# Causal masking of the attention score blocks, and the handoff of probabilities between the scalar, Pool and tensor engines

A Trainium2 kernel in raw Bass, reviewed for correctness before it was run.

## The reference

~~~python
import numpy as np
import jax
import jax.numpy as jnp
def _softmax(x, axis=-1):
    return jax.nn.softmax(x, axis=axis)
def _gelu(x):
    return jax.nn.gelu(x, approximate=True)
def _silu(x):
    return jax.nn.silu(x)
def _sigmoid(x):
    return jax.nn.sigmoid(x)
def _layernorm(x, axis=-1, eps=1e-05):
    m = jnp.mean(x, axis=axis, keepdims=True)
    v = jnp.var(x, axis=axis, keepdims=True)
    return (x - m) / jnp.sqrt(v + eps)
def _scatter_add(tgt, idx, src, axis=0):
    return tgt.at[idx].add(src)
def _segment_sum(src, seg, n):
    return jax.ops.segment_sum(src, seg, n)
kernel_name = 'mk_prb_d1_jaxref_r8_8be2cf'
def setup_inputs(seed: int=0):
    np.random.seed(seed)
    _w = jnp.asarray
    def _L0_attn_setup():
        import jax, jax.numpy as jnp
        import numpy as np
        N_EMBD = 128
        N_HEAD = 16
        HEAD_DIM = N_EMBD // N_HEAD
        KV_RANK = 32
        Q_RANK = 64
        ROPE_DIM = 32
        B, T = (2, 256)
        EPS = 1e-06
        def _rope_tables(T, dim):
            inv_freq = 1.0 / 10000.0 ** (np.arange(0, dim, 2, dtype=np.float32) / dim)
            t = np.arange(T, dtype=np.float32)
            freqs = np.outer(t, inv_freq)
            emb = np.concatenate([freqs, freqs], -1)
            return (jnp.asarray(np.cos(emb)), jnp.asarray(np.sin(emb)))
        def _apply_rope(x, cos, sin):
            d2 = x.shape[-1] // 2
            x1, x2 = (x[..., :d2], x[..., d2:])
            rot = jnp.concatenate([-x2, x1], axis=-1)
            return x * cos[None, None, :, :] + rot * sin[None, None, :, :]
        key = jax.random.key(seed)
        ks = jax.random.split(key, 10)
        def w(k, fan_in, fan_out):
            return jax.random.normal(k, (fan_in, fan_out), dtype=jnp.float32) * fan_in ** (-0.5)
        return {'x': jax.random.normal(ks[0], (B, T, N_EMBD), dtype=jnp.float32), 'W_kv': w(ks[1], N_EMBD, KV_RANK), 'g_kv': jnp.ones((KV_RANK,), dtype=jnp.float32), 'W_kdec': w(ks[2], KV_RANK, N_HEAD * HEAD_DIM), 'W_vdec': w(ks[3], KV_RANK, N_HEAD * HEAD_DIM), 'W_q': w(ks[4], N_EMBD, Q_RANK), 'W_qdec': w(ks[5], Q_RANK, N_HEAD * HEAD_DIM), 'W_krope': w(ks[6], N_EMBD, N_HEAD * ROPE_DIM), 'W_qrope': w(ks[7], Q_RANK, N_HEAD * ROPE_DIM), 'W_o': w(ks[8], N_HEAD * HEAD_DIM, N_EMBD)}
    _L0_attn_in = _L0_attn_setup()
    def _L0_ffn_setup():
        import jax, jax.numpy as jnp
        import numpy as np
        B, S, H = (2, 256, 128)
        F = 512
        E = 8
        TOP_K = 2
        SHARED_SCALE = 0.1
        EPS = 1e-09
        def _moe_forward(x3, Wg, W1, b1, W2, b2, Ws1, bs1, Ws2, bs2):
            b, s, h = x3.shape
            x = x3.reshape(-1, h)
            T = x.shape[0]
            logits = x @ Wg
            probs = jax.nn.softmax(logits, axis=-1)
            vals, idx = jax.lax.top_k(probs, TOP_K)
            weights = vals / (jnp.sum(vals, axis=-1, keepdims=True) + EPS)
            cw = jnp.zeros((T, E), dtype=x.dtype).at[jnp.arange(T)[:, None], idx].set(weights)
            hpre = jnp.einsum('th,ehf->tef', x, W1) + b1
            act = jax.nn.silu(hpre)
            y = jnp.einsum('tef,efh->teh', act, W2) + b2
            out = jnp.einsum('te,teh->th', cw, y)
            shared = jax.nn.silu(x @ Ws1 + bs1) @ Ws2 + bs2
            out = out + SHARED_SCALE * shared
            return out.reshape(b, s, h)
        key = jax.random.key(seed)
        ks = jax.random.split(key, 10)
        sc = 0.02
        return {'hidden_states': jax.random.normal(ks[0], (B, S, H), dtype=jnp.float32), 'Wg': jax.random.normal(ks[1], (H, E), dtype=jnp.float32) * sc, 'W1': jax.random.normal(ks[2], (E, H, F), dtype=jnp.float32) * sc, 'b1': jnp.zeros((E, F), dtype=jnp.float32), 'W2': jax.random.normal(ks[3], (E, F, H), dtype=jnp.float32) * sc, 'b2': jnp.zeros((E, H), dtype=jnp.float32), 'Ws1': jax.random.normal(ks[4], (H, F), dtype=jnp.float32) * sc, 'bs1': jnp.zeros((F,), dtype=jnp.float32), 'Ws2': jax.random.normal(ks[5], (F, H), dtype=jnp.float32) * sc, 'bs2': jnp.zeros((H,), dtype=jnp.float32)}
    _L0_ffn_in = _L0_ffn_setup()
    _d = {'L0_attn_x': _L0_attn_in['x'], 'L0_attn_W_kv': _L0_attn_in['W_kv'], 'L0_attn_g_kv': _L0_attn_in['g_kv'], 'L0_attn_W_kdec': _L0_attn_in['W_kdec'], 'L0_attn_W_vdec': _L0_attn_in['W_vdec'], 'L0_attn_W_q': _L0_attn_in['W_q'], 'L0_attn_W_qdec': _L0_attn_in['W_qdec'], 'L0_attn_W_krope': _L0_attn_in['W_krope'], 'L0_attn_W_qrope': _L0_attn_in['W_qrope'], 'L0_attn_W_o': _L0_attn_in['W_o'], 'L0_ffn_Wg': _L0_ffn_in['Wg'], 'L0_ffn_W1': _L0_ffn_in['W1'], 'L0_ffn_b1': _L0_ffn_in['b1'], 'L0_ffn_W2': _L0_ffn_in['W2'], 'L0_ffn_b2': _L0_ffn_in['b2'], 'L0_ffn_Ws1': _L0_ffn_in['Ws1'], 'L0_ffn_bs1': _L0_ffn_in['bs1'], 'L0_ffn_Ws2': _L0_ffn_in['Ws2'], 'L0_ffn_bs2': _L0_ffn_in['bs2']}
    _x0 = _d['L0_attn_x']
    _d['L0_attn_x'] = jax.random.normal(jax.random.fold_in(jax.random.key(seed), 1), (16, 256, 128), dtype=_x0.dtype)
    del _x0
    return _d
def reference(L0_attn_x, L0_attn_W_kv, L0_attn_g_kv, L0_attn_W_kdec, L0_attn_W_vdec, L0_attn_W_q, L0_attn_W_qdec, L0_attn_W_krope, L0_attn_W_qrope, L0_attn_W_o, L0_ffn_Wg, L0_ffn_W1, L0_ffn_b1, L0_ffn_W2, L0_ffn_b2, L0_ffn_Ws1, L0_ffn_bs1, L0_ffn_Ws2, L0_ffn_bs2):
    def _L0_attn_ref(x, W_kv, g_kv, W_kdec, W_vdec, W_q, W_qdec, W_krope, W_qrope, W_o):
        import jax, jax.numpy as jnp
        import numpy as np
        N_EMBD = 128
        N_HEAD = 16
        HEAD_DIM = N_EMBD // N_HEAD
        KV_RANK = 32
        Q_RANK = 64
        ROPE_DIM = 32
        B, T = (2, 256)
        EPS = 1e-06
        def _rope_tables(T, dim):
            inv_freq = 1.0 / 10000.0 ** (np.arange(0, dim, 2, dtype=np.float32) / dim)
            t = np.arange(T, dtype=np.float32)
            freqs = np.outer(t, inv_freq)
            emb = np.concatenate([freqs, freqs], -1)
            return (jnp.asarray(np.cos(emb)), jnp.asarray(np.sin(emb)))
        def _apply_rope(x, cos, sin):
            d2 = x.shape[-1] // 2
            x1, x2 = (x[..., :d2], x[..., d2:])
            rot = jnp.concatenate([-x2, x1], axis=-1)
            return x * cos[None, None, :, :] + rot * sin[None, None, :, :]
        Bx, Tx, C = x.shape
        kv_c = x @ W_kv
        kv_c = kv_c * jax.lax.rsqrt(jnp.mean(kv_c * kv_c, axis=-1, keepdims=True) + EPS) * g_kv
        q_c = x @ W_q
        def heads(y, d):
            return y.reshape(Bx, Tx, N_HEAD, d).transpose(0, 2, 1, 3)
        k_content = heads(kv_c @ W_kdec, HEAD_DIM)
        v = heads(kv_c @ W_vdec, HEAD_DIM)
        q_content = heads(q_c @ W_qdec, HEAD_DIM)
        k_rope = heads(x @ W_krope, ROPE_DIM)
        q_rope = heads(q_c @ W_qrope, ROPE_DIM)
        cos, sin = _rope_tables(Tx, ROPE_DIM)
        q_rope = _apply_rope(q_rope, cos, sin)
        k_rope = _apply_rope(k_rope, cos, sin)
        q = jnp.concatenate([q_content, q_rope], axis=-1)
        k = jnp.concatenate([k_content, k_rope], axis=-1)
        scale = 1.0 / jnp.sqrt(jnp.float32(q.shape[-1]))
        scores = jnp.einsum('bhqd,bhkd->bhqk', q, k) * scale
        causal = jnp.tril(jnp.ones((Tx, Tx), dtype=bool))
        scores = jnp.where(causal[None, None], scores, jnp.float32(-jnp.inf))
        attn = jax.nn.softmax(scores, axis=-1)
        out = jnp.einsum('bhqk,bhkd->bhqd', attn, v)
        out = out.transpose(0, 2, 1, 3).reshape(Bx, Tx, N_HEAD * HEAD_DIM)
        return out @ W_o
    def _L0_ffn_ref(hidden_states, Wg, W1, b1, W2, b2, Ws1, bs1, Ws2, bs2):
        import jax, jax.numpy as jnp
        import numpy as np
        B, S, H = (2, 256, 128)
        F = 512
        E = 8
        TOP_K = 2
        SHARED_SCALE = 0.1
        EPS = 1e-09
        def _moe_forward(x3, Wg, W1, b1, W2, b2, Ws1, bs1, Ws2, bs2):
            b, s, h = x3.shape
            x = x3.reshape(-1, h)
            T = x.shape[0]
            logits = x @ Wg
            probs = jax.nn.softmax(logits, axis=-1)
            vals, idx = jax.lax.top_k(probs, TOP_K)
            weights = vals / (jnp.sum(vals, axis=-1, keepdims=True) + EPS)
            cw = jnp.zeros((T, E), dtype=x.dtype).at[jnp.arange(T)[:, None], idx].set(weights)
            hpre = jnp.einsum('th,ehf->tef', x, W1) + b1
            act = jax.nn.silu(hpre)
            y = jnp.einsum('tef,efh->teh', act, W2) + b2
            out = jnp.einsum('te,teh->th', cw, y)
            shared = jax.nn.silu(x @ Ws1 + bs1) @ Ws2 + bs2
            out = out + SHARED_SCALE * shared
            return out.reshape(b, s, h)
        return _moe_forward(hidden_states, Wg, W1, b1, W2, b2, Ws1, bs1, Ws2, bs2)
    x = L0_attn_x
    xn = _layernorm(x, axis=-1)
    x = x + _L0_attn_ref(xn, L0_attn_W_kv, L0_attn_g_kv, L0_attn_W_kdec, L0_attn_W_vdec, L0_attn_W_q, L0_attn_W_qdec, L0_attn_W_krope, L0_attn_W_qrope, L0_attn_W_o) + _L0_ffn_ref(xn, L0_ffn_Wg, L0_ffn_W1, L0_ffn_b1, L0_ffn_W2, L0_ffn_b2, L0_ffn_Ws1, L0_ffn_bs1, L0_ffn_Ws2, L0_ffn_bs2)
    return x
_drawn_inputs = setup_inputs
def setup_inputs(seed=0):
    import zlib
    import numpy as np
    out = dict(_drawn_inputs(seed))
    spreads = {'L0_attn_g_kv': (1.0, 0.2),
     'L0_ffn_b1': (0.0, 0.504),
     'L0_ffn_b2': (0.0, 0.1),
     'L0_ffn_bs1': (0.0, 0.8),
     'L0_ffn_bs2': (0.0, 0.8)}
    factors = {'L0_ffn_Ws1': 8.0, 'L0_ffn_Ws2': 8.0}
    for name, (base, spread) in spreads.items():
        noise = np.random.default_rng([zlib.crc32(name.encode()), seed]).standard_normal(out[name].shape)
        drawn = base * np.exp(spread * noise) if base else spread * noise
        out[name] = jnp.asarray(drawn.astype(out[name].dtype))
    for name, factor in factors.items():
        out[name] = (out[name] * factor).astype(out[name].dtype)
    return out
~~~

## The kernel before

This version passed the check below.

Parts that the change does not touch are left out, as marked.

~~~python
from contextlib import ExitStack
import concourse.bass as bass
from concourse import mybir
F32 = mybir.dt.float32
F32R = mybir.dt.float32r
BF16 = mybir.dt.bfloat16
ALU = mybir.AluOpType
ACT = mybir.ActivationFunctionType
AX = mybir.AxisListType
P = 128
B, T, C = 16, 256, 128
NT = T // P
TILES = B * NT
H, DC, DR = 16, 8, 32
D = DC + DR
HD = H * DC
RKV, RQ = 32, 64
E, F = 8, 512
FC = F // P
NE = E + 1
SCALE = float(D) ** -0.5
NEG = -1.0e30
KQ = 3 * D
KK = KQ + 2
GH = H // 2
GW = GH * DC
SMW = RKV + RQ + E
DIAG = P + DC
LN_EPS, RMS_EPS, TOP_EPS = 1e-5, 1e-6, 1e-9
SMALL_STEPS, ROT_STEPS = 13, 2 * (4 + 2)
INIT = 1 + NT * 2 + NT + 5
STEPS = H
SHIFT = 3
PV_LAG = 2
UNITS_AT = {
# ... lines 36 to 42 left out
UNITS = [u for s in sorted(UNITS_AT) for u in UNITS_AT[s]]
MT_STEP = 1
PROJ_AT = {1: ("q", 0), 3: ("q", 1), 5: ("k", 0), 7: ("k", 1)}
ROT_AT = {2: ("q", 0), 4: ("q", 1), 6: ("k", 0), 8: ("k", 1)}
HIGH_AT = {3: ("q", 0), 5: ("q", 1), 6: ("k", 0), 9: ("k", 1)}
XN_STEP, NORM_STEP, XT_STEP, SM_STEP, QK_STEP = 8, 6, 9, 11, 15
BY_DVE = (("t", 0, "q", 0), ("t", 0, "q", 4), ("t", 1, "k", 4), ("t", 1, "q", 4))
INV_STEP = 8
WO_STEP = 9
B_UNITS = len(UNITS) + 1
B_FREES = len(UNITS) // 2
PROJ_UNITS = 4 * NT
# ... lines 55 to 79 left out
def build(nc, x, W_kv, g_kv, W_kdec, W_vdec, W_q, W_qdec, W_krope, W_qrope, W_o,
# ... lines 81 to 83 left out
    parts_d = nc.dram_tensor("xn_parts", (P, 2, B * T), F32R).ap()
    with ExitStack() as ctx:
        def sb(name, shape, dt):
            return ctx.enter_context(nc.sbuf_tensor(name, shape, dt))
        def sem(name):
            return ctx.enter_context(nc.semaphore(name))
        xres = sb("xres", [P, TILES, C], F32)
        lg = sb("lg", [P, TILES, E], F32)
        with ExitStack() as raw:
            w2 = raw.enter_context(nc.sbuf_tensor("w2", [P, NE, FC, C], F32))
            w1raw = raw.enter_context(nc.sbuf_tensor("w1raw", [P, E, F], F32))
        w2lo = sb("w2lo", [P, NE, FC, C], F32R)
        w2hi = sb("w2hi", [P, E, FC, C], F32R)
        bias1 = sb("bias1", [P, NE * FC], F32)
        b2x = sb("b2x", [2 * NE, C], F32)
        wo = sb("wo", [HD, C], F32)
        wsm = sb("wsm", [P, 2 * P], F32R)
        wkr = sb("wkr", [P, 2, H * DR], F32R)
        wqa = sb("wqa", [2 * RQ, H, D], F32R)
        wqb = sb("wqb", [2 * RQ, H, D], F32R)
        wkv = sb("wkv", [3 * RKV, 2 * HD], F32R)
        ident = sb("ident", [P, P], F32)
        identr = sb("identr", [P, P], F32R)
        identb = sb("identb", [P, P], BF16)
        mask_qk = sb("mask_qk", [P, P], BF16)
        cosx = sb("cosx", [P, NT, D], F32)
        sins = sb("sins", [P, NT, DR], F32)
        QK = sb("QK", [P, 2, 2, H, T], F32R)
        stk = {(s, j): sb(f"stk_{s}{j}", [P, H, KQ if s == "q" else KK], F32R)
               for s in "qk" for j in range(NT)}
        vpad = sb("vpad", [P, NT * H * P + P], F32)
        vraw = sb("vraw", [P, 2, NT, HD], F32)
        prob = sb("prob", [P, 4, 3 * P], F32)
        r = {s: sb(f"rot_{s}", [P, H, D], F32) for s in "qk"}
        t2 = sb("t2", [P, H, DR], F32)
        st6 = sb("st6", [P, NT, 6], F32)
        mv = sb("mv", [P, NT, 2], F32)
        rstd = sb("rstd", [P, NT], F32)
        mhalf = sb("mhalf", [P, NT], F32)
        unit = sb("unit", [P, H], F32)
        pace = sb("pace", [P, 1], F32)
        pace_pool = sb("pace_pool", [P, 1], F32)
        xn = sb("xn", [P, NT, C], F32)
        xhl = sb("xhl", [P, 2, 2, T], F32R)
        smt = sb("smt", [P, NT, SMW], F32)
        sq = sb("sq", [P, NT, RKV], F32)
        ss = sb("ss", [P, NT], F32)
        rs = sb("rs", [P, NT], F32)
        qs = sb("qs", [P, NT, 2, RQ], F32R)
        ks = sb("ks", [P, NT, 3, RKV], F32R)
        qsT = sb("qsT", [2 * RQ, NT, P], F32R)
        ksT = sb("ksT", [3 * RKV, NT, P], F32R)
        mx = sb("mx", [P, 3, H], F32)
        nhl = sb("nhl", [P, NT, 2, H], F32R)
        mT = sb("mT", [2 * H, T], F32R)
        numden = sb("numden", [P, 2, T], F32)
        num, den = numden[:, 0, :], numden[:, 1, :]
        oT = sb("oT", [P, T], F32)
        cw = sb("cw", [P, TILES, NE], F32)
        rsm = sb("rsm", [P, 3, TILES], F32)
        raw_kr = r["q"][:, :, :].rearrange("p h d -> p (h d)")[:, 0:H * DR]
        raw_qr = r["k"][:, :, :].rearrange("p h d -> p (h d)")[:, 0:H * DR]
        raw_sm = t2[:, :, :].rearrange("p h d -> p (h d)")[:, 0:SMW]
        raw_qd = t2[:, :, :].rearrange("p h d -> p (h d)")[:, P:P + HD]
        raw_kv = t2[0:3 * RKV, :, :].rearrange("p h d -> p (h d)")[:, 2 * P:2 * P + 2 * HD]
        g_rep = sq[0:3 * RKV, 0, 0:1]
        kv_hi = qs[0:3 * RKV, :, :, :].rearrange("p j a r -> p (j a r)")
        braw = numden[0:NE * FC, 0, 0:P]
        w1p = QK[:, 0, :, :, :].rearrange("p a h t -> p a (h t)")[:, :, 0:E * F]
        tile512 = lambda n: vpad[:, n * 4 * P:(n + 1) * 4 * P]
        act = [tile512(c) for c in range(FC)]
        w_rep = [tile512(FC + n) for n in range(2)]
# ... lines 156 to 173 left out
        banks = [ctx.enter_context(nc.psum_tensor(f"bank{i}", [P, 512], F32)) for i in range(8)]
        B_PS, ST_PS, PV_PS = banks[2:4], banks[4:6], banks[6:8]
# ... lines 176 to 183 left out
        N_X = 4
        XL = TILES // N_X
# ... lines 186 to 192 left out
        s_init = sem("buffers_preset")
        s_wsplit = sem("attention_weights_split")
        s_biasT = sem("expert_bias_turned")
        s_bias = sem("expert_bias_ready")
        s_xn = sem("xn_ready")
        s_var = sem("variance_ready")
        s_rstd = sem("deviation_inverted")
        s_ms = sem("mean_square_ready")
        s_rs = sem("mean_square_inverted")
        s_xh = sem("xn_high_ready")
        s_xl = sem("xn_low_ready")
        s_xst = [sem(f"xn_parts{i}_stored") for i in range(2)]
        s_smh = sem("small_high_read")
        s_small = sem("small_stacks_ready")
        s_smT = sem("small_stacks_turned")
        s_afill = sem("small_bank_filled")
        s_pfill = sem("projection_bank_filled")
        s_pfree = [sem(f"projection_bank{i}_free") for i in range(2)]
        s_bfill = sem("stack_bank_filled")
        s_bfree = [sem(f"stack_bank{i}_free") for i in range(2)]
        s_rot = {s: sem(f"rotated_{s}") for s in "qk"}
        s_v = sem("values_ready")
        s_hi = {s: sem(f"high_{s}_stacked") for s in "qk"}
        s_dup = {s: sem(f"high_{s}_stacked_again") for s in "qk"}
        s_lo = {s: sem(f"low_{s}_stacked") for s in "qk"}
        s_nm = sem("negative_max_ready")
        s_mT = sem("max_rows_ready")
        s_mrow = sem("max_rows_placed")
        s_st = sem("scores_done")
        s_exp = sem("probs_ready")
        s_masked = sem("probs_masked")
        s_pv = sem("head_values_done")
        s_vp = sem("values_placed")
        s_ev = sem("group_values_read")
        s_oT = sem("attention_normed")
        s_wo = sem("attention_projected")
        s_acc = sem("attention_added")
        c_a = sem("dve_small_steps")
        c_r = sem("dve_rotation_steps")
        c_b = sem("dve_second_tile_maxima")
        c_n = sem("dve_negative_max_high")
        c_c = sem("dve_sum_inverted")
        c_s = sem("dve_setup_steps")
        s_w1h = sem("w1_high_ready")
        s_w1l = sem("w1_low_ready")
        s_ws = sem("shared_weights_loaded")
        c_rt = sem("dve_router_steps")
        s_rt = sem("router_logits_less_max")
        s_exr = sem("router_exp_ready")
        s_cw = sem("chunk_weights_ready")
        s_xc = [sem(f"xn_chunk{i}_loaded") for i in range(2)]
        s_l1 = sem("hidden_done")
        s_act = [sem(f"activation{c}_ready") for c in range(FC)]
        s_ahi = sem("activation_high_ready")
        s_alo = sem("activation_low_ready")
        s_l2 = sem("expert_out_done")
        s_rep = sem("expert_weights_spread")
        s_repc = sem("expert_weights_copied")
        s_yw = sem("expert_out_weighted")
        s_ys = sem("expert_out_added")
        s_cwh = sem("chunk_weights_high_ready")
# ... lines 254 to 265 left out
        CHUNKS = TILES // 4
        WA_LOADS = 4 + 5
        WM_LOADS = 7
# ... lines 269 to 280 left out
        def stored_before(b, par):
            return 8 * (b - par)
        def scores_of(b, s):
            return (b, s - SHIFT) if s >= SHIFT else (b - 1, s - SHIFT + H)
        def values_of(b, s):
            return (b, s - SHIFT - PV_LAG) if s >= SHIFT + PV_LAG else (b - 1, s - SHIFT - PV_LAG + H)
        @block.sync
        def _(sp):
# ... lines 289 to 293 left out
            for dst, src, n in ((raw_qr, W_qrope, 2), (raw_qd, W_qdec, 2), (raw_kv[:, 0:HD], W_kdec, 3),
                                (raw_kv[:, HD:2 * HD], W_vdec, 3), (g_rep, g_kv.rearrange("(r a) -> r a", a=1), 3)):
                rows, cols = src.shape
                sp.dma_start(dst[0:n * rows, :], src.unsqueeze(0).to_broadcast([n, rows, cols])).then_inc(s_wa, 16)
            rope_v = rope.rearrange("(j p) c -> p j c", p=P)
            sp.dma_start(cosx[:, :, :], rope_v[:, :, 0:D]).then_inc(s_wr, 16)
# ... lines 300 to 346 left out
            sp.wait_ge(s_out, 16 * CHUNKS)
        @block.gpsimd
        def _(pool):
            nc.gpsimd.memset(ident[:, :], 0.0).then_inc(s_const, 1)
            nc.gpsimd.memset(mask_qk[:, :], 0.0).then_inc(s_const, 1)
            nc.gpsimd.memset(tri8[:, :, :], 1.0).then_inc(s_const, 1)
            pool.wait_ge(s_const, 3)
            nc.gpsimd.affine_select(out=ident[:, :], in_=ident[:, :], compare_op=ALU.not_equal, fill=1.0,
                                    base=0, pattern=[[-1, P]], channel_multiplier=1).then_inc(s_const, 1)
            nc.gpsimd.affine_select(out=mask_qk[:, :], in_=mask_qk[:, :], compare_op=ALU.is_ge, fill=NEG,
                                    base=0, pattern=[[-1, P]], channel_multiplier=1).then_inc(s_const, 1)
            nc.gpsimd.affine_select(out=tri8[:, :, :], in_=tri8[:, :, :], compare_op=ALU.is_gt, fill=0.0,
                                    base=0, pattern=[[1, E], [-1, E]], channel_multiplier=0).then_inc(s_const, 1)
            nc.gpsimd.memset(vpad[:, :], 0.0).then_inc(s_init, 1)
            pool.wait_ge(s_init, 1)
            for n in range(NT * 2):
                ones = diagonal(n * GH * P + GW)
                nc.gpsimd.memset(ones, 1.0).then_inc(s_init, 1)
            for j in range(NT):
                nc.gpsimd.memset(stk["k", j][:, :, KQ:KK].bitcast(F32), 1.0).then_inc(s_init, 1)
            nc.gpsimd.memset(wsm[:, :].bitcast(F32), 0.0).then_inc(s_init, 1)
            nc.gpsimd.memset(wqb[:, :, :].bitcast(F32), 0.0).then_inc(s_init, 1)
            nc.gpsimd.memset(cw[:, :, E:NE], 0.1).then_inc(s_init, 1)
            nc.gpsimd.memset(mhalf[:, :], -0.5).then_inc(s_init, 1)
            nc.gpsimd.memset(unit[:, :], 1.0).then_inc(s_init, 1)
            pool.wait_ge(s_init, INIT)
            def place(b, g, par):
                if g == 0:
                    pool.wait_ge(s_v, NT * (b + 1))
                at_least(pool, s_pv, (b - 1) * H + (g + 1) * GH)
                for j in range(NT):
                    nc.gpsimd.tensor_tensor(
                        diagonal((j * H + g * GH) * P),
                        vraw[:, par, j, g * GW:(g + 1) * GW].rearrange("p (h d) -> p h d", d=DC),
                        unit[:, 0:GH].unsqueeze(2).to_broadcast([P, GH, DC]), ALU.mult).then_inc(s_vp, 1)
            def stack_low(b, side, j):
                low = 2 if side == "q" else 1
                pool.wait_ge(s_hi[side], b * NT + j + 1)
                nc.gpsimd.tensor_tensor(stk[side, j][:, :, low * D:(low + 1) * D], r[side][:, :, :],
                                        stk[side, j][:, :, 0:D], ALU.subtract).then_inc(s_lo[side], 1)
            def stack_again(b, side, j):
                again = 1 if side == "q" else 2
                pool.wait_ge(s_hi[side], b * NT + j + 1)
                nc.gpsimd.tensor_tensor(stk[side, j][:, :, again * D:(again + 1) * D], stk[side, j][:, :, 0:D],
                                        unit[:, :].unsqueeze(2).to_broadcast([P, H, D]), ALU.mult).then_inc(s_dup[side], 1)
            def turn(b, par):
                for s in range(STEPS):
                    bb, h = scores_of(b, s)
                    if known(bb):
                        at_least(pool, s_masked, bb * H + h)
                        pool.wait_ge(s_exp, bb * H + h + 1)
                        nc.gpsimd.tensor_tensor(pace_pool[:, :], unit[:, 0:1], unit[:, 0:1], ALU.mult)
                        blocks = prob[:, h % 4, :].rearrange("p (a q) -> p a q", a=3)[:, 0:3:2, :]
                        nc.gpsimd.affine_select(out=blocks, in_=blocks, compare_op=ALU.is_ge, fill=0.0, base=0,
                                                pattern=[[0, 2], [1, P]], channel_multiplier=-1).then_inc(s_masked, 1)
                    if known(b) and s == 0:
                        place(b, 0, par)
                    if known(b) and s == SHIFT + PV_LAG - 1:
                        place(b, 1, par)
                    if known(b + 2) and s in HIGH_AT:
                        stack_low(b + 2, *HIGH_AT[s])
                    if known(b + 2) and s - 1 in HIGH_AT:
                        stack_again(b + 2, *HIGH_AT[s - 1])
                    if known(b + 3) and s == NORM_STEP:
                        pool.wait_ge(s_var, b + 4)
                        nc.gpsimd.tensor_tensor(rstd[:, :], rstd[:, :], mhalf[:, :], ALU.pow).then_inc(s_rstd, 1)
                    if known(b + 3) and s == SM_STEP + 1:
                        pool.wait_ge(s_ms, b + 4)
                        nc.gpsimd.tensor_tensor(rs[:, :], rs[:, :], mhalf[:, :], ALU.pow).then_inc(s_rs, 1)
            run_turns(pool, turn)
            pool.wait_ge(s_bfill, B * B_UNITS)
            nc.gpsimd.memset(pick.bitcast(F32), 0.0).then_inc(s_pick, 1)
            for n in range(2):
                pool.wait_ge(s_pick, n + 1)
                nc.gpsimd.affine_select(out=pick, in_=pick.bitcast(F32), compare_op=ALU.not_equal, fill=1.0,
                                        base=-n * NE, pattern=[[-1, NE], [0, P]], channel_multiplier=1).then_inc(s_pick, 1)
        @block.scalar
        def _(sc):
            act_f = nc.scalar.activation
            sc.wait_ge(s_const, 6)
            act_f(identr[:, :], ident[:, :], ACT.Copy).then_inc(s_cast, 1)
            act_f(identb[:, :], ident[:, :], ACT.Copy).then_inc(s_cast, 1)
            def turn(b, par):
                for s in range(STEPS):
                    bb, h = scores_of(b, s)
                    if known(bb):
                        n = bb * H + h
                        sc.wait_ge(s_st, n + 1)
                        at_least(sc, s_pv, n - 3)
                        act_f(prob[:, h % 4, :], ST_PS[h % 2][:, 0:3 * P], ACT.Exp, scale=SCALE).then_inc(s_exp, 1)
                    bb, h = values_of(b, s)
                    if known(bb) and h % GH == GH - 1:
                        g = h // GH
                        rows = slice(g * GW, (g + 1) * GW)
                        sc.wait_ge(s_pv, bb * H + h + 1)
                        at_least(sc, s_oT, bb)
                        act_f(num[rows], PV_PS[g][0:GW, 0:T], ACT.Copy).then_inc(s_ev, 1)
                        act_f(den[rows], PV_PS[g][GW:2 * GW, 0:T], ACT.Copy).then_inc(s_ev, 1)
# ... lines 445 to 451 left out
                    if known(b + 1):
                        for what in UNITS_AT.get(s, ()):
# ... lines 454 to 458 left out
                            sc.wait_ge(s_bfill, (b + 1) * B_UNITS + units_until(what))
                            at_least(sc, s_st, (b - 1) * H + h0 + 4)
                            act_f(QK[0:rows, (par + 1) % 2, "qk".index(side), h0:h0 + 4, j * P:(j + 1) * P],
                                  B_PS[bank][0:rows, :].rearrange("p (h t) -> p h t", h=4),
# ... lines 463 to 501 left out
                    if isinstance(b, int) and b == B - 1:
                        if 5 <= s < 5 + E:
                            e = s - 5
                            if e == 0:
                                sc.wait_ge(s_wm, 16 * WM_LOADS)
                                sc.wait_ge(s_st, (B - 1) * H)
                            act_f(w1_part(e, 0, 0, F), w1raw[:, e, :], ACT.Copy).then_inc(s_w1h, 1)
                        if 7 <= s:
# ... lines 510 to 521 left out
            def chunks(g):
                for n in range(2):
                    for e in range(NE):
                        m = n * NE + e
                        M = g * (2 * NE) + m
# ... lines 527 to 547 left out
        def _(dve):
            V = nc.vector
            steps = Chain(dve, c_s, 0, 0)
            dve.wait_ge(s_wa, 16 * WA_LOADS)
            dve.wait_ge(s_init, INIT)
            steps.add(V.tensor_scalar(raw_kv, raw_kv, g_rep, None, ALU.mult))
            steps.add(V.tensor_copy(wsm[:, 0:SMW], raw_sm))
            steps.add(V.tensor_copy(wkr[:, 0, :], raw_kr))
# ... lines 556 to 588 left out
            def normalised(b):
# ... lines 590 to 592 left out
                for j in range(NT):
                    at = slice(i + j, i + j + 1) if isinstance(b, int) else bass.ds(i + j, 1)
                    V.tensor_scalar(xn[:, j:j + 1, :], xres[:, at, :], mv[:, j, 0:1], rstd[:, j:j + 1],
                                    ALU.subtract, ALU.mult).then_inc(s_xn, 1)
            def small_products(b, steps):
                low = banks[1][:, :].rearrange("p (j c) -> p j c", j=NT)
# ... lines 599 to 610 left out
                steps.need()
                V.tensor_scalar(rs[:, :], ss[:, :], 1.0 / RKV, RMS_EPS, ALU.mult, ALU.add).then_inc(s_ms, 1)
            def small_stacks(b, steps):
                kv, qc = smt[:, :, 0:RKV], smt[:, :, RKV:RKV + RQ]
# ... lines 615 to 621 left out
            def rotate(b, side, j, steps):
# ... lines 623 to 648 left out
                V.tensor_tensor(out[:, :, DC:D], out[:, :, DC:D], t2[:, :, :], ALU.add).then_inc(s_rot[side], 1)
            def turned(ps, hs, j, steps, bank):
                hh, n = DR // 2, hs.stop - hs.start
                steps.add(V.tensor_tensor(t2[:, hs, 0:hh], ps[:, :, hh:DR],
                                          sins[:, j, 0:hh].unsqueeze(1).to_broadcast([P, n, hh]), ALU.mult))
                V.tensor_tensor(t2[:, hs, hh:DR], ps[:, :, 0:hh],
                                sins[:, j, hh:DR].unsqueeze(1).to_broadcast([P, n, hh]), ALU.mult)\
                    .then_inc(s_pfree[bank], 1)
            def place_stack(b, what, par):
# ... lines 658 to 660 left out
                dve.wait_ge(s_bfill, b * B_UNITS + units_until(what))
                at_least(dve, s_st, (b - 2) * H + h0 + 4)
                V.tensor_copy(QK[0:rows, par, "qk".index(side), h0:h0 + 4, j * P:(j + 1) * P],
                              B_PS[bank][0:rows, :].rearrange("p (h t) -> p h t", h=4)).then_inc(s_bfree[bank], 1)
            router_steps = Chain(dve, c_rt, 0, 0)
            def router(part):
                steps = router_steps
                bc = lambda t: t.unsqueeze(2).to_broadcast([P, TILES, E])
                top, tot, inv = rsm[:, 0, :], rsm[:, 1, :], rsm[:, 2, :]
                if part == 0:
# ... lines 671 to 678 left out
                elif part == 1:
# ... lines 680 to 683 left out
                    steps.need()
                    steps.add(V.tensor_tensor(pr, pr, bc(inv), ALU.mult))
                    steps.need()
                elif part < 2 + TILES // 8:
                    q = part - 2
                    ts = slice(8 * q, 8 * q + 8)
                    mine = pr[:, ts, :].unsqueeze(3).to_broadcast([P, 8, E, E])
                    other = pr[:, ts, :].unsqueeze(2).to_broadcast([P, 8, E, E])
                    steps.add(V.tensor_tensor(cmp_gt, other, mine, ALU.is_gt))
                    steps.add(V.tensor_tensor(cmp_eq, other, mine, ALU.is_equal))
                    steps.need()
                    steps.add(V.tensor_tensor(cmp_eq, cmp_eq, tri8[:, :, :].unsqueeze(1).to_broadcast([P, 8, E, E]), ALU.mult))
                    steps.need()
                    steps.add(V.tensor_tensor(cmp_gt, cmp_gt, cmp_eq, ALU.add))
# ... lines 698 to 700 left out
                else:
                    steps.add(V.tensor_scalar(rank, rank, 2.0, None, ALU.is_lt))
                    steps.need()
                    steps.add(V.tensor_tensor(pr, pr, rank, ALU.mult))
                    steps.need()
                    steps.add(V.tensor_reduce(tot, pr, AX.X, ALU.add))
# ... lines 707 to 710 left out
                    steps.need()
                    steps.add(V.tensor_tensor(cw[:, :, 0:E], pr, bc(inv), ALU.mult))
                    steps.need()
            def turn(b, par):
                small = Chain(dve, c_a, b + 3, SMALL_STEPS)
                rot = Chain(dve, c_r, b + 2, ROT_STEPS)
                for s in range(STEPS):
                    if known(b - 1) and s == INV_STEP:
# ... lines 719 to 721 left out
                        at_least(dve, s_wo, b - 1)
                        V.tensor_tensor(oT[:, :], num, den, ALU.mult).then_inc(s_oT, 1)
                    if known(b - 1) and s == WO_STEP + 1:
                        dve.wait_ge(s_wo, b)
# ... lines 726 to 730 left out
                    if known(b + 1):
# ... lines 732 to 734 left out
                        for what in UNITS_AT.get(s, ()):
# ... lines 736 to 738 left out
                            dve.wait_ge(s_bfill, (b + 1) * B_UNITS + units_until(what))
                            ps = B_PS[bank]
                            V.tensor_reduce(mx[:, :, h], ps[:, 0:3 * P].rearrange("p (a c) -> p a c", a=3),
                                            AX.X, ALU.max).then_inc(s_bfree[bank], 1)
                        if s == max(UNITS_AT):
# ... lines 744 to 747 left out
                            at_least(dve, s_bfill, (b + 1) * B_UNITS)
                            V.tensor_scalar(nhl[:, :, 0, :], mx[:, 0:NT, :], -1.0, None, ALU.mult).then_inc(c_n, 1)
                            dve.wait_ge(c_n, b + 2)
                            V.scalar_tensor_tensor(out=nhl[:, :, 1, :], in0=mx[:, 0:NT, :], scalar=-1.0,
                                                   in1=nhl[:, :, 0, :], op0=ALU.mult, op1=ALU.subtract).then_inc(s_nm, 1)
                    if known(b + 3):
                        if s == NORM_STEP:
# ... lines 755 to 789 left out
            def add_expert(g, n, e):
                m = n * NE + e
                M = g * (2 * NE) + m
                dve.wait_ge(s_l2, M + 1)
                dve.wait_ge(s_repc, M + 1)
                at_least(dve, s_ys, M)
                V.tensor_tensor(y_w, banks[4 + m % 2][:, :], w_rep[m % 2], ALU.mult).then_inc(s_yw, 1)
                dve.wait_ge(s_yw, M + 1)
                if e == 0:
# ... lines 799 to 806 left out
            def chunks(g):
                for n in range(2):
# ... lines 809 to 814 left out
                    for e in range(NE):
                        m = n * NE + e
                        M = g * (2 * NE) + m
                        for c in range(FC):
                            dve.wait_ge(s_ahi, M * FC + c + 1)
                            V.tensor_tensor(aparts[:, m % 2, 1, c, :], act[c], aparts[:, m % 2, 0, c, :],
                                            ALU.subtract).then_inc(s_alo, 1)
                        if e == 0 and n == 1:
                            finish(g, 0)
                        if e == 0 and n == 0 and not isinstance(g, int):
                            finish(g - 1, 1)
                        if e > 0:
                            add_expert(g, n, e - 1)
                        if isinstance(g, int) and m == 1:
                            dve.wait_ge(s_w1h, NE)
                            V.tensor_tensor(w1_part(E, 1, 0, F), ws1raw, w1_part(E, 0, 0, F),
                                            ALU.subtract).then_inc(s_w1l, 1)
                    add_expert(g, n, NE - 1)
            run_chunks(dve, chunks)
            finish(CHUNKS // 2 - 1, 1)
        @block.tensor
        def _(pe):
            mm = nc.tensor.matmul
            pe.wait_ge(s_const, 6)
            pe.wait_ge(s_cast, 2)
            pe.wait_ge(s_wsplit, 1)
            def head_scores(b, h, par):
                ps, n = ST_PS[h % 2], b * H + h
                q, k = QK[0:KK, par, 0, h, :], QK[0:KK, par, 1, h, :]
                if h == 0:
                    pe.wait_ge(s_mrow, 16 * (b + 1))
                at_least(pe, s_exp, n - 1)
                mm(ps[:, P:3 * P], k[:, P:T], q, start=True, stop=True, skip_group_check=True)
                mm(ps[:, 0:T], k[:, 0:P], q, start=True, stop=True, skip_group_check=True).then_inc(s_st, 1)
            def head_values(b, h):
                g, ps = h // GH, PV_PS[h // GH]
                if h % GH == 0:
                    pe.wait_ge(s_vp, (2 * b + g + 1) * NT)
                    at_least(pe, s_ev, 4 * b - 2 + 2 * g)
                    if g == 1:
                        at_least(pe, s_acc, b)
                pe.wait_ge(s_masked, b * H + h + 1)
                p = prob[:, h % 4, :]
                mm(ps[:, 0:T], vpad[:, h * P:(h + 1) * P], p[:, 0:T], start=(h % GH == 0), stop=False)
                mm(ps[:, P:T], vpad[:, (H + h) * P:(H + h + 1) * P], p[:, T:3 * P],
                   start=False, stop=(h % GH == GH - 1)).then_inc(s_pv, 1)
            def output_projection(b):
                pe.wait_ge(s_oT, b + 1)
                for j in range(NT):
                    ins = mm(PV_PS[1][:, j * P:(j + 1) * P], oT[:, j * P:(j + 1) * P], wo[:, :], start=True, stop=True)
                ins.then_inc(s_wo, 1)
            def turn_stacks(b, what):
                _, j, side, h0 = what
                rows = KK if side == "k" else KQ
                u, bank = UNITS.index(what), bank_of(what)
                if h0 == 0:
                    pe.wait_ge(s_dup[side], b * NT + j + 1)
                    pe.wait_ge(s_lo[side], b * NT + j + 1)
                at_least(pe, s_bfree[bank], b * B_FREES + u // 2)
                if u == 1:
                    at_least(pe, s_mT, b)
                for i in range(4):
                    ins = nc.tensor.transpose(B_PS[bank][0:rows, i * P:(i + 1) * P].bitcast(F32R),
                                              stk[side, j][:, h0 + i, 0:rows], identr[:, :])
                ins.then_inc(s_bfill, 1)
            def scores_for_max(b, what, par):
                h, u, bank = what[1], UNITS.index(what), bank_of(what)
                ps = B_PS[bank]
                q, k = QK[0:KQ, par, 0, h, :], QK[0:KQ, par, 1, h, :]
                last = max((("t", j, side, h // 4 * 4) for j in range(NT) for side in "qk"), key=UNITS.index)
                for i in range(2):
                    n = max(u // 2 if i == bank else 0, uses_until(last, i) if h % 4 == 0 else 0)
                    if n:
                        pe.wait_ge(s_bfree[i], b * B_FREES + n)
                mm(ps[:, 0:T], q[:, 0:P], k, start=True, stop=False, skip_group_check=True)
                mm(ps[:, P:3 * P], q[:, P:T], k, start=True, stop=False, skip_group_check=True)
                diag = ps[:, 0:3 * P].rearrange("p (a c) -> p a c", a=3)[:, 0:3:2, :]
                mm(diag, identb[:, :], mask_qk[:, :].unsqueeze(1).to_broadcast([P, 2, P]), start=False, stop=True,
                   skip_group_check=True).then_inc(s_bfill, 1)
            def turn_maxima(b):
                pe.wait_ge(s_nm, b + 1)
# ... lines 896 to 900 left out
            def project(b, side, j, par):
# ... lines 902 to 905 left out
                if side == "q":
                    for half in range(2):
                        bank = 1 - half
                        at_least(pe, s_pfree[bank], k0)
                        hs = slice(half * GH, (half + 1) * GH)
                        ps = banks[bank][:, 0:GH * D]
                        mm(ps, qrow, wqa[:, hs, :].rearrange("p h d -> p (h d)"), start=True, stop=False)
                        mm(ps, qrow, wqb[:, hs, :].rearrange("p h d -> p (h d)"), start=False, stop=True)\
                            .then_inc(s_pfill, 1)
                else:
                    pe.wait_ge(s_pfree[0], k0)
                    mm(banks[0][:, 0:2 * HD], kvrow, wkv[:, :], start=True, stop=True).then_inc(s_pfill, 1)
                    pe.wait_ge(s_pfree[1], k0)
                    mm(banks[1][:, :], xh, wkr[:, 0, :], start=True, stop=False)
                    mm(banks[1][:, :], xl, wkr[:, 0, :], start=False, stop=False)
                    mm(banks[1][:, :], xh, wkr[:, 1, :], start=False, stop=True).then_inc(s_pfill, 1)
            def values_and_projection(b, s):
                bb, h = values_of(b, s)
                if known(bb):
                    head_values(bb, h)
                if isinstance(b, int) and b == B and s == WO_STEP - 1:
                    for i in range(2):
# ... lines 928 to 933 left out
            def turn(b, par):
                for s in range(STEPS):
                    bb, h = scores_of(b, s)
                    if known(bb):
                        head_scores(bb, h, par if s >= SHIFT else (par + 1) % 2)
                    if isinstance(b, int) and b == -1 and s == 0:
                        pe.wait_ge(s_wb, 16 * 2)
# ... lines 941 to 956 left out
                    if known(b + 3):
# ... lines 958 to 963 left out
                        if s == SM_STEP:
                            pe.wait_ge(s_xl, b + 4)
                            at_least(pe, s_pfree[1], 4 * (b + 3))
                            for j in range(NT):
                                for a in range(2):
                                    ins = mm(banks[1][:, j * T:(j + 1) * T],
                                             xhl[:, (par + 1) % 2, a, j * P:(j + 1) * P], wsm[:, :],
                                             start=(a == 0), stop=(a == 1))
# ... lines 972 to 981 left out
            def hidden(g, n, e):
# ... lines 983 to 987 left out
                for c in range(FC):
                    at_least(pe, s_act[c], g * (2 * NE) + m)
                    for i, (w, a) in enumerate(((0, 0), (0, 1), (1, 0))):
                        ins = mm(banks[c][:, :], w1_part(e, w, c * P, P), xc[n][:, a, :], start=(i == 0), stop=(i == 2))
                    ins.then_inc(s_l1, 1)
            run_turns(pe, turn)
            pe.wait_ge(s_exp, H * B)
            pe.wait_ge(s_ev, 4 * B)
            pe.wait_ge(s_acc, B)
            def spread(g, n, e):
                m = n * NE + e
                at_least(pe, s_repc, g * (2 * NE) + m)
                mm(banks[6][:, :], pick[:, e, :], cwT, start=True, stop=True).then_inc(s_rep, 1)
            def expert_out(g, n, e):
                m = n * NE + e
                M = g * (2 * NE) + m
                out_ps = banks[4 + m % 2]
                at_least(pe, s_yw, M - 1)
                for c in range(FC):
                    pe.wait_ge(s_ahi, M * FC + c + 1)
                    for w in range(2):
                        mm(out_ps[:, :], w2_part(e, w, c), aparts[:, m % 2, 0, c, :], start=(c == 0 and w == 0), stop=False)
                for c in range(FC):
                    pe.wait_ge(s_alo, M * FC + c + 1)
                    ins = mm(out_ps[:, :], w2_part(e, 0, c), aparts[:, m % 2, 1, c, :], start=False, stop=(c == FC - 1))
                ins.then_inc(s_l2, 1)
            def turn_sum(g, n):
# ... lines 1015 to 1021 left out
            def chunks(g):
                for n in range(2):
# ... lines 1024 to 1034 left out
                    for e in range(NE):
# ... lines 1036 to 1040 left out
                        if e == 0:
# ... lines 1042 to 1045 left out
                            for a in range(2):
                                ins = mm(banks[7][:, :], b2p[:, a, :], cwT, start=(a == 0), stop=(a == 1))
                            ins.then_inc(s_b2, 1)
            run_chunks(pe, chunks)
            turn_sum(CHUNKS // 2 - 1, 1)
_INS = ['L0_attn_x', 'L0_attn_W_kv', 'L0_attn_g_kv', 'L0_attn_W_kdec', 'L0_attn_W_vdec', 'L0_attn_W_q',
# ... lines 1052 to 1058 left out
def kernel(**inputs):
# ... lines 1060 to 1064 left out
    for name in _INS:
        a = np.ascontiguousarray(inputs[name])
        arrays[f"in_{name}"] = a
        args.append(nc.dram_tensor(f"in_{name}", a.shape, mybir.dt.from_np(a.dtype), kind="ExternalInput").ap())
    table = rope_table(np)
    arrays["in_rope"] = table
    args.append(nc.dram_tensor("in_rope", table.shape, F32, kind="ExternalInput").ap())
    args.append(nc.dram_tensor("out", (B, T, C), F32, kind="ExternalOutput").ap())
# ... lines 1073 to 1076 left out
~~~

## The change

The causal mask moves from a Pool `affine_select` on the exponentiated probabilities to a bf16 matmul that adds -1e30 to the two diagonal score blocks in PSUM before the exponential. The transposed mask comes from using `mask_qk` as the stationary operand against a broadcast identity. Pool loses its waits on `s_masked` and `s_exp`, one pacing op and one select per head. The value matmuls can then start directly on `s_exp`, with `s_masked` and `pace_pool` gone.

~~~diff
--- before.py
+++ after.py
@@ -121,9 +121,8 @@
         rstd = sb("rstd", [P, NT], F32)
         mhalf = sb("mhalf", [P, NT], F32)
         unit = sb("unit", [P, H], F32)
         pace = sb("pace", [P, 1], F32)
-        pace_pool = sb("pace_pool", [P, 1], F32)
         xn = sb("xn", [P, NT, C], F32)
         xhl = sb("xhl", [P, 2, 2, T], F32R)
         smt = sb("smt", [P, NT, SMW], F32)
         sq = sb("sq", [P, NT, RKV], F32)
@@ -219,9 +218,8 @@
         s_mT = sem("max_rows_ready")
         s_mrow = sem("max_rows_placed")
         s_st = sem("scores_done")
         s_exp = sem("probs_ready")
-        s_masked = sem("probs_masked")
         s_pv = sem("head_values_done")
         s_vp = sem("values_placed")
         s_ev = sem("group_values_read")
         s_oT = sem("attention_normed")
@@ -390,16 +388,8 @@
                 nc.gpsimd.tensor_tensor(stk[side, j][:, :, again * D:(again + 1) * D], stk[side, j][:, :, 0:D],
                                         unit[:, :].unsqueeze(2).to_broadcast([P, H, D]), ALU.mult).then_inc(s_dup[side], 1)
             def turn(b, par):
                 for s in range(STEPS):
-                    bb, h = scores_of(b, s)
-                    if known(bb):
-                        at_least(pool, s_masked, bb * H + h)
-                        pool.wait_ge(s_exp, bb * H + h + 1)
-                        nc.gpsimd.tensor_tensor(pace_pool[:, :], unit[:, 0:1], unit[:, 0:1], ALU.mult)
-                        blocks = prob[:, h % 4, :].rearrange("p (a q) -> p a q", a=3)[:, 0:3:2, :]
-                        nc.gpsimd.affine_select(out=blocks, in_=blocks, compare_op=ALU.is_ge, fill=0.0, base=0,
-                                                pattern=[[0, 2], [1, P]], channel_multiplier=-1).then_inc(s_masked, 1)
                     if known(b) and s == 0:
                         place(b, 0, par)
                     if known(b) and s == SHIFT + PV_LAG - 1:
                         place(b, 1, par)
@@ -843,18 +833,21 @@
                 q, k = QK[0:KK, par, 0, h, :], QK[0:KK, par, 1, h, :]
                 if h == 0:
                     pe.wait_ge(s_mrow, 16 * (b + 1))
                 at_least(pe, s_exp, n - 1)
-                mm(ps[:, P:3 * P], k[:, P:T], q, start=True, stop=True, skip_group_check=True)
-                mm(ps[:, 0:T], k[:, 0:P], q, start=True, stop=True, skip_group_check=True).then_inc(s_st, 1)
+                mm(ps[:, P:3 * P], k[:, P:T], q, start=True, stop=False, skip_group_check=True)
+                mm(ps[:, 0:T], k[:, 0:P], q, start=True, stop=False, skip_group_check=True)
+                diag = ps[:, 0:3 * P].rearrange("p (a c) -> p a c", a=3)[:, 0:3:2, :]
+                mm(diag, mask_qk[:, :], identb[:, :].unsqueeze(1).to_broadcast([P, 2, P]), start=False, stop=True,
+                   skip_group_check=True).then_inc(s_st, 1)
             def head_values(b, h):
                 g, ps = h // GH, PV_PS[h // GH]
                 if h % GH == 0:
                     pe.wait_ge(s_vp, (2 * b + g + 1) * NT)
                     at_least(pe, s_ev, 4 * b - 2 + 2 * g)
                     if g == 1:
                         at_least(pe, s_acc, b)
-                pe.wait_ge(s_masked, b * H + h + 1)
+                pe.wait_ge(s_exp, b * H + h + 1)
                 p = prob[:, h % 4, :]
                 mm(ps[:, 0:T], vpad[:, h * P:(h + 1) * P], p[:, 0:T], start=(h % GH == 0), stop=False)
                 mm(ps[:, P:T], vpad[:, (H + h) * P:(H + h + 1) * P], p[:, T:3 * P],
                    start=False, stop=(h % GH == GH - 1)).then_inc(s_pv, 1)
~~~

## The check

The check is the build for the chip, then a run in the instruction-level simulator with its race detector on. The run must end, and the outputs must be finite and agree with the reference within bounds. The ways it can end:

A. it passes
B. a data race: two accesses to the same memory (SBUF, PSUM or DRAM) that nothing orders, a PSUM bank conflict among them
C. a semaphore race: a wait that different increments can meet, or an increment or clear that is not ordered with a wait and can change what the wait sees
D. deadlock or hang: instructions wait on each other for ever, whether the build finds the cycle, the simulator stops, or the run times out
E. NaN or inf turns up in an output or on the way
F. wrong values: finite, but they differ from the reference by more than the check allows
G. a read of memory that was never written or still holds another tile's data, or an access out of bounds
H. the build refuses the kernel: no space, an operand or instruction that the hardware rules do not allow, or a check of the builder such as low-precision accumulation
I. the chip stops the program with an error

## The review, before the run

**Score bank, written bits (least trusted place).** `ST_PS[h % 2]` is one 2 KiB bank, and three matmuls now write it.

1. `mm(ps[:, P:3 * P], k[:, P:T], q, start=True, stop=False, ...)` writes columns 128..383. Columns 256..383 hold key block 1 × query block 1. Columns 128..255 are a by-product.
2. `mm(ps[:, 0:T], k[:, 0:P], q, start=True, stop=False, ...)` overwrites columns 0..255 with key block 0 × both query blocks.
3. `mm(diag, mask_qk[:, :], ..., start=False, stop=True, ...)` targets columns 0..127 and 256..383.

The Trainium skill's PSUM page says a starting matmul clears the written bits of the whole 2 KiB bank in the quadrants it writes, leaving the data alone. It also says a non-starting matmul adds where the bit is set and overwrites where it is clear. All 128 partitions are written here, so all four quadrants are affected.

After matmul 2, the bits are set on columns 0..255 and clear on 256..383. The mask matmul therefore adds on 0..127, as intended, but replaces 256..383. That block becomes 0 where allowed and -1e30 elsewhere. Both the scores and the negative maximum carried by the extra rows of `k` and `q` are lost.

The old code was safe with the same two starts because nothing accumulated afterwards. The data in 256..383 survived the bit clear and `Exp` read it intact.

**Does the same idiom in `scores_for_max` clear the suspicion?** No. There the second start writes `ps[:, P:3 * P]`, so the mask overwrites columns 0..127 and the row maximum for query block 0 comes out as 0. That value is only the softmax shift. Scaled scores have a spread near 1, so exp without a shift stays small and the ratio is unchanged. The old version passes under either reading, so its pass proves nothing about the bits.

**Size of the error.** For queries 128..255, every allowed key in block 1 gets exp(0) = 1. Keys in block 0 get exp(SCALE·(s − max)) ≤ 1. Numerator and denominator use the same wrong weights, so the result is finite but close to a plain average over block 1. Attention output in half the rows of every batch and head moves by roughly its own size, about 0.1 against outputs near 1. A kernel that splits operands into high and low F32R parts will not be allowed that.

**Mask orientation.** `mask_qk[q, k]` is NEG for k > q. As the stationary operand it is transposed against the identity, giving [k, q] with NEG where k > q. This is right. Products are -1e30·0 or -1e30·1, so no NaN arises. exp(-1.6e29) is 0.

**Shapes and dtypes.** `diag` is [128, 2, 128] with a step of 256 columns, the same form as in `scores_for_max`. bf16 matmuls already follow F32R ones in one bank there. `identb` and `mask_qk` are covered by `pe.wait_ge(s_cast, 2)` and `pe.wait_ge(s_const, 6)`.

**Score bank reuse.** `at_least(pe, s_exp, n - 1)` means exp of head n−2 has finished before head n writes the same bank. `s_st` still rises once per head, now on the last of the three matmuls. Safe.

**`prob` reuse.** ScalarE waits for `s_pv` ≥ n−3, so values of head n−4 are done before slot h%4 is rewritten. PE waits for `s_exp` ≥ bb·H+h+1 before reading. Pool no longer touches `prob`. Safe.

**Pool ordering after the removal.** `place` keeps its `s_v` and `s_pv` waits, the stack ops keep `s_hi`, and the powers keep `s_var` and `s_ms`. The `pick` memset waits for all B·B_UNITS fills. The storage behind `pick` is not shown, which leaves a small residual race risk.

**Deadlock.** PE issues scores of head n two steps before its values. Exp of n needs values of n−4, issued at step n−2. There is no cycle, and the wait graph only lost edges.

**Chances.** A 7%, B 3%, C 1%, D 1%, E 2%, F 82%, G 1%, H 2%, I 1%.

Forecast: F

## The result

The version gave wrong values.

~~~text
output 0 (16, 256, 128): relative error 8.311e-02 (under 2e-2 is asked for); farthest at (14, 154, 21): -0.622389554977417 for 0.16617035865783691
~~~

## The repair

A later version passed the same check. Against the failing version:

~~~diff
--- before.py
+++ after.py
@@ -828,20 +828,22 @@
             pe.wait_ge(s_const, 6)
             pe.wait_ge(s_cast, 2)
             pe.wait_ge(s_wsplit, 1)
             def head_scores(b, h, par):
                 ps, n = ST_PS[h % 2], b * H + h
                 q, k = QK[0:KK, par, 0, h, :], QK[0:KK, par, 1, h, :]
                 if h == 0:
                     pe.wait_ge(s_mrow, 16 * (b + 1))
                 at_least(pe, s_exp, n - 1)
-                mm(ps[:, P:3 * P], k[:, P:T], q, start=True, stop=False, skip_group_check=True)
+                heads = QK[0:KK, par, :, :, :].rearrange("p s h t -> p (s h t)")
+                late = heads[:, h * T + P:h * T + 3 * P]
                 mm(ps[:, 0:T], k[:, 0:P], q, start=True, stop=False, skip_group_check=True)
+                mm(ps[:, T:2 * T], k[:, P:T], late, start=False, stop=False, skip_group_check=True)
                 diag = ps[:, 0:3 * P].rearrange("p (a c) -> p a c", a=3)[:, 0:3:2, :]
                 mm(diag, mask_qk[:, :], identb[:, :].unsqueeze(1).to_broadcast([P, 2, P]), start=False, stop=True,
                    skip_group_check=True).then_inc(s_st, 1)
             def head_values(b, h):
                 g, ps = h // GH, PV_PS[h // GH]
                 if h % GH == 0:
                     pe.wait_ge(s_vp, (2 * b + g + 1) * NT)
                     at_least(pe, s_ev, 4 * b - 2 + 2 * g)
                     if g == 1:
~~~

## Why

**The fault.** The three lines in `head_scores` that now share one score bank do not form an accumulation group:

`mm(ps[:, P:3 * P], k[:, P:T], q, start=True, stop=False, skip_group_check=True)`
`mm(ps[:, 0:T], k[:, 0:P], q, start=True, stop=False, skip_group_check=True)`
`mm(diag, mask_qk[:, :], ..., start=False, stop=True, ...)`

The Trainium skill's PSUM page says that a matmul with the `first_mm` flag, which `start=True` stands for here, clears the written bits of its whole 2 KiB bank, in the quadrants it writes, and leaves the data in place. A matmul without that flag adds where the bit is set and overwrites where it is clear.

The order of events for each head is this:

1. The first matmul writes columns 128 to 383 and sets their bits. Columns 256 to 383 hold key block 1 against query block 1.
2. The second matmul also has `start=True`. It clears every bit of the bank and sets only those of columns 0 to 255. The data in 256 to 383 survives with clear bits.
3. `diag` covers columns 0 to 127 and 256 to 383. The mask is added to the first block and replaces the second.

Columns 256 to 383 then hold 0 where the key is allowed and -1e30 elsewhere. The scores are gone, and so is the negative maximum brought in by the two extra rows. `ACT.Exp` makes 1 of every allowed key in that block.

The reported element fits. Row 154 is in query block 1 and has 27 allowed keys there, 128 to 154, each weighted 1. Keys of block 0 keep their shifted weights. Numerator and denominator use the same weights, so the result is finite and wrong.

Before the change both matmuls also had `start=True`, but nothing accumulated afterwards. The surviving data was read intact.

**The repair.** The matmul on `ps[:, 0:T]` now comes first and is the only one with `start=True`. The other has `start=False` and writes `ps[:, T:2 * T]`, columns 256 to 511. Their bits are clear, so it overwrites and sets them. The mask then finds set bits under both diagonal blocks and adds to both.

The move of the columns is needed too. With `start=False` on the old range, columns 128 to 255 would have had key block 1 × query block 0 added to wanted scores.

`late` supplies the matching moving operand: query block 1 of head `h`, then 128 further columns. Those land in columns 384 to 511, which the `Exp` over `[:, 0:3 * P]` does not read. They carry no result.

This cures the cause. The mask matmul, its operand order, the removal of `s_masked` and the wait on `s_exp` are unchanged in the passing version, so none of them is wrong in itself; the mask matmul did harm through the clear bits that it met.

**Not settled.** No run shows the contents of a bank. `scores_for_max` keeps two starts with overlapping ranges. By the same rule its mask replaces columns 0 to 127, so the maximum for query block 0 becomes 0. That changes only the softmax shift, and the version passes with it. Whether a second operand of 128 columns, `q[:, P:T]` into `ps[:, T:3 * P]`, would do as well was not run.

## On a chip

Yes. The Trainium skill's PSUM page gives the bank-wide clearing and the overwriting as measured on trn2 silicon, and says that such a mistake gives wrong numbers with no error. No chip run is shown.

## The review in hindsight

The review was right, both in letter and in mechanism. The deciding step was following the bits column by column: "After matmul 2, the bits are set on columns 0..255 and clear on 256..383." It did not stop at the fact that the data was still there.

It also refused to take the same pattern in `scores_for_max` as proof of safety, because there the overwritten value is only a softmax shift. The passing repair leaves that function alone, which agrees.

The placement in queries 128 to 255 fits row 154, the one row that the message names. The size was estimated rather than derived: "about 0.1 against outputs near 1". The overall relative error came out at 8.311e-02, but the farthest element is off by about 0.79. The claim that the bound would not allow the error leaned on the kernel's high and low operand split, not on any stated tolerance.

## What to carry to other kernels

When an accumulating matmul is added to a PSUM bank that already takes several starting matmuls, write down which columns have their written bits set after each one. A later start clears the bits of the whole bank, in the quadrants it writes, but leaves the data, so code that only reads the bank can be right and become wrong once something accumulates there. Check that no start in the same bank and quadrant falls between a write and the matmul that is to add to it, and that a non-starting write meant to overwrite lands on columns whose bits are clear. A similar pattern elsewhere that passes is evidence only if its result matters to the output.
